# A change to a kernel

A Trainium2 kernel in raw Bass. Each change is traced through the code before it is run; then its result is given, and at the end why.

## The inputs

The reference program's inputs, by name, type and shape:

~~~text
L0_attn_x: float32 [1, 2048, 128]
L0_attn_kernel: float32 [3, 16, 128, 64]
L0_attn_WO: float32 [1, 1024, 128]
L0_ffn_W1: float32 [512, 128]
L0_ffn_b1: float32 [512]
L0_ffn_W2: float32 [128, 512]
L0_ffn_b2: float32 [128]
L1_attn_qkv_w: float32 [3072, 128]
L1_attn_out_w: float32 [128, 1024]
L1_attn_bias_p: float32 [16, 1, 1]
L1_attn_bias_a: float32 [16, 1, 1]
L1_attn_rope_freqs: float32 [32]
L1_ffn_Wr: float32 [128, 8]
L1_ffn_br: float32 [8]
L1_ffn_ln_g: float32 [128]
L1_ffn_ln_b: float32 [128]
L1_ffn_W1: float32 [8, 128, 512]
L1_ffn_b1: float32 [8, 512]
L1_ffn_W2: float32 [8, 512, 128]
L1_ffn_b2: float32 [8, 128]
~~~

## The kernel

This version passes the check below. Parts that the changes do not touch are left out, as marked.

~~~python
import concourse.bass as bass
from concourse import mybir
from contextlib import ExitStack
F32 = mybir.dt.float32
F16 = mybir.dt.float16
BF16 = mybir.dt.bfloat16
ALU = mybir.AluOpType
ACT = mybir.ActivationFunctionType
AX = mybir.AxisListType
P = 128
D = 128
S = 2048
H = 16
DH = 64
NT = S // P
QC = 512
NC = S // QC
NCH = H * NC
NS = NT // 2
# ... lines 20 to 25 stand in the diff
RING = 6
LAG = 2
ROUND = 12582912.0
LINE = 2 * S
SEGS = P // H
# ... lines 31 to 35 left out
class Memory:
    def __init__(self, nc, ctx):
        self.nc, self.ctx = nc, ctx
    def sb(self, name, shape, dt=F32):
        return self.ctx.enter_context(self.nc.sbuf_tensor(name, shape, dt))
    def ps(self, name, shape, dt=F32):
        return self.ctx.enter_context(self.nc.psum_tensor(name, shape, dt))
    def sem(self, name):
        return self.ctx.enter_context(self.nc.semaphore(name))
def flat(ap):
    return ap.rearrange("p a b -> p (a b)")
def constants_stage(nc, k, x):
    with ExitStack() as ctx:
        m = Memory(nc, ctx)
        zeroed, made, loaded = m.sem("c_zeroed"), m.sem("c_made"), m.sem("c_loaded")
        block = ctx.enter_context(nc.Block())
        @block.sync
        def _(sp):
            sp.dma_start(k.x[:, :, :], x.rearrange("a (t p) m -> p (a t) m", p=P)).then_inc(loaded, 16)
            sp.wait_ge(loaded, 16)
        @block.gpsimd
        def _(pool):
            nc.gpsimd.memset(k.ident[:, :], 0.0).then_inc(zeroed, 1)
            nc.gpsimd.memset(k.ones[:, :], 1.0)
            pool.wait_ge(zeroed, 1)
            nc.gpsimd.affine_select(out=k.ident[:, :], in_=k.ident[:, :], compare_op=ALU.not_equal, fill=1.0,
                                    base=0, pattern=[[-1, P]], channel_multiplier=1).then_inc(made, 1)
            pool.wait_ge(made, 1)
            nc.gpsimd.tensor_copy(k.ident16[:, :], k.ident[:, :])
def layernorm_stage(nc, k, tag, src, dst, dstT, affine=None):
    with ExitStack() as ctx:
        m = Memory(nc, ctx)
        stats, mv = m.sb(tag + "stats", [P, NT, 6]), m.sb(tag + "mv", [P, NT, 2])
        std, rstd = m.sb(tag + "std", [P, NT]), m.sb(tag + "rstd", [P, NT])
        tp = m.ps(tag + "tp", [P, 4, 4, P])
        stats_done, mv_done, var_done = m.sem(tag + "stats_done"), m.sem(tag + "mv_done"), m.sem(tag + "var_done")
        std_done, rstd_done, tile_done = m.sem(tag + "std_done"), m.sem(tag + "rstd_done"), m.sem(tag + "tile_done")
        turned, copied, scaled = m.sem(tag + "turned"), m.sem(tag + "copied"), m.sem(tag + "scaled")
        block = ctx.enter_context(nc.Block())
        @block.vector
        def _(ve):
# ... lines 77 to 88 left out
            for t in range(NT):
# ... lines 90 to 93 left out
                else:
                    gain, shift, _ = affine
# ... lines 96 to 101 left out
        def _(pe):
            for t in range(NT):
                pe.wait_ge(tile_done, t + 1)
                nc.tensor.transpose(tp[:, t // 4, t % 4, :], dst[:, t, :], k.ident[:, :]).then_inc(turned, 1)
        @block.scalar
        def _(act):
            act.wait_ge(var_done, 1)
            nc.scalar.activation(std[:, :], std[:, :], ACT.Sqrt).then_inc(std_done, 1)
            for g in range(4):
                act.wait_ge(turned, 4 * g + 4)
                nc.scalar.activation(dstT[:, 4 * g * P:4 * (g + 1) * P], flat(tp[:, g, :, :]), ACT.Copy)\
                   .then_inc(copied, 1)
def ternary_ffn_stage(nc, k, t_in, gate, w0, w0_loaded):
    with ExitStack() as ctx:
        m = Memory(nc, ctx)
        W1, b1, W2, b2 = (t_in["L0_ffn_" + name] for name in ("W1", "b1", "W2", "b2"))
        Wqkv, Wo = t_in["L1_attn_qkv_w"], t_in["L1_attn_out_w"]
        NW = 3 * H * DH // P
        NG = (NW + H) // 4
        w = m.sb("tf_w", [P, 2, FF])
        mag = m.sb("tf_mag", [P, 2, FF])
        part, scale = m.sb("tf_part", [P, 2]), m.sb("tf_scale", [P, 2])
# ... lines 124 to 127 left out
        room = flat(k.va[:, :, :])
        hT = room[:, 0:FT * S].rearrange("p (j s) -> p j s", j=FT)
        raw = room[:, FT * S:FT * S + NW * D].rearrange("p (t m) -> p t m", m=D)
        out2 = room[:, FT * S + NW * D:FT * S + NW * D + 2 * H * DH].rearrange("p (h a d) -> p h a d", h=H, a=2)
        pos = k.room[:, 2 * S:3 * S].bitcast(mybir.dt.int32)
        ang, turns = flat(k.acc[:, :, :]), flat(gate[:, :, :])
        freq = m.sb("tf_freq", [P, 1])
        hi, lo = m.sb("tf_hi", [P, 6]), m.sb("tf_lo", [P, 6])
# ... lines 136 to 147 stand in the diff
        block = ctx.enter_context(nc.Block())
        @block.sync
        def _(sp):
            sp.dma_start(w[:, 0, :].rearrange("p (j m) -> p j m", m=D),
                         W1.rearrange("(j p) m -> p j m", p=P)).then_inc(loaded, 16)
            sp.dma_start(w[:, 1, :], W2).then_inc(loaded, 16)
            sp.dma_start(bias1[:, :], b1.rearrange("(j p) -> p j", p=P),
                         allow_slow_non_contiguous=True).then_inc(loaded, 16)
            sp.dma_start(bias2[:, :], b2.rearrange("(a d) -> a d", a=1)).then_inc(loaded, 16)
            for q in range(P // 32):
                sp.dma_start(freq[32 * q:32 * q + 32, :], t_in["L1_attn_rope_freqs"].rearrange("(d a) -> d a", a=1),
                             allow_slow_non_contiguous=True).then_inc(freq_loaded, 16)
            for dst, src in ((k.slope, t_in["L1_attn_bias_p"]), (k.rate, t_in["L1_attn_bias_a"])):
                sp.dma_start(dst[:, :], bass.AP(src.tensor, src.offset, [[1, H], [0, P // H], [1, 1]]),
                             allow_slow_non_contiguous=True).then_inc(slopes_loaded, 16)
# ... lines 163 to 170 stand in the diff
        @block.scalar
        def _(act):
            act.wait_ge(loaded, 64)
            for i in range(2):
                nc.scalar.activation(mag[:, i, :], w[:, i, :], ACT.Abs).then_inc(mags, 1)
            for i in range(2):
                act.wait_ge(turned, i + 1)
                nc.scalar.activation(wT[:, i, :], ps[:, 1 + i, :], ACT.Copy).then_inc(copied, 1)
            for j in range(FT):
                for c in range(NC):
                    n = NC * j + c
                    act.wait_ge(up, n + 1)
                    nc.scalar.activation(hT[:, j, c * QC:(c + 1) * QC], ps[:, n % 4, :], ACT.Gelu,
                                         bias=bias1[:, j:j + 1]).then_inc(act_done, 1)
# ... lines 185 to 189 left out
            for g in range(NG):
                act.wait_ge(w_turned, g + 1)
                n = 4 * g
                if n < NW:
                    i, at = n // 8, (n % 8) * P
                    dst = k.w1[:, i, at:at + 4 * P]
                else:
                    dst = flat(k.wo1[:, n - NW:n - NW + 4, :])
                nc.scalar.activation(dst, ps[:, g % 4, :], ACT.Copy).then_inc(w_copied, 1)
# ... lines 199 to 205 left out
        def _(ve):
            done = 0
            def link(ins):
                nonlocal done
                done += 1
                ins.then_inc(chain, 1)
                ve.wait_ge(chain, done)
# ... lines 213 to 256 left out
        def _(pe):
# ... lines 258 to 284 left out
            for q in range(NT):
# ... lines 286 to 289 left out
                last = nc.tensor.matmul(o, k.ones[0:1, 0:P], bias2[:, :], start=False, stop=True)
# ... lines 291 to 297 left out
def start_weight_loads(nc, k, w, W, Wo, loaded):
    with nc.Block() as block:
        @block.sync
        def _(sp):
            for i in range(3):
                sp.dma_start(w[:, i, :].rearrange("p (h d) -> p h d", h=H),
                             W[i].rearrange("h m d -> m h d")).then_inc(loaded, 16)
            for half in range(2):
                sp.dma_start(k.wo[half * DH:(half + 1) * DH, :, :],
                             Wo[0].rearrange("(d h) m -> d h m", h=H)).then_inc(loaded, 16)
# ... lines 308 to 310 left out
def qkv_stage(nc, k, layer, w, rope=None):
    rotate = rope is not None
    with ExitStack() as ctx:
# ... lines 314 to 319 left out
        NB = 4
        ps = m.ps(g + "ps", [P, NB, 1024])
        oh, ol = m.sb(g + "oh", [P, 2, S], F16), m.sb(g + "ol", [P, 2, S], F16)
        t1 = m.sb(g + "t1", [P, 3, 1024]) if rotate else None
        t2 = m.sb(g + "t2", [P, 3, 1024]) if rotate else None
        chain, turned, peaked = m.sem(g + "chain"), m.sem(g + "turned"), m.sem(g + "peaked")
        job, high, low, stored = m.sem(g + "job"), m.sem(g + "high"), m.sem(g + "low"), [m.sem(g + "stored0"), m.sem(g + "stored1")]
# ... lines 327 to 332 stand in the diff
        @block.sync
        def _(sp):
            if layer == 0:
                sp.wait_ge(line_done, 1)
                sp.dma_start(k.bias_line.rearrange("h (s i) -> (h s) i", i=SEG), k.line[:, :]).then_inc(line_stored, 16)
            for n in range(2 * (H // 2)):
                pr, i = divmod(n, 2)
                sp.wait_ge(high, NV + 2 * n + 2)
                sp.wait_ge(low, NV + 2 * n + 2)
                sp.dma_start(k.qk_high[i, pr], oh[:, n % 2, :]).then_inc(stored[n % 2], 16)
                sp.dma_start(k.qk_low[i, pr], ol[:, n % 2, :]).then_inc(stored[n % 2], 16)
            for b in range(2):
                sp.wait_ge(stored[b], 32 * (H // 2))
            if layer == 0:
                sp.wait_ge(line_stored, 16)
        @block.vector
        def _(ve):
            done = 0
            def link(ins):
                nonlocal done
                done += 1
                ins.then_inc(chain, 1)
                ve.wait_ge(chain, done)
            if layer == 0:
                ve.wait_ge(turned, 1)
                link(nc.vector.reduce_max(peak[:, :], ps[0:6, 0, 0:P], AX.X))
                link(nc.vector.tensor_scalar(peak[:, :], peak[:, :], PEAK_MIN, None, ALU.max))
                nc.vector.tensor_scalar(diag[:, :], k.ident[0:6, 0:6], peak[:, 0:1], None, ALU.mult).then_inc(scaled, 1)
# ... lines 361 to 387 left out
            for j, (pr, i, half) in enumerate(pairs):
# ... lines 389 to 408 left out
                nc.vector.tensor_tensor(ol[:, b, sl], ps[:, n % NB, :], oh[:, b, sl], ALU.subtract).then_inc(low, 1)
# ... lines 410 to 416 left out
        def _(act):
            for n in range(NV):
                act.wait_ge(job, n + 1)
                nc.scalar.activation(k.va[:, n, 0:512], ps[:, n % NB, 0:512], ACT.Copy).then_inc(high, 1)
            for j, (pr, i, half) in enumerate(pairs):
# ... lines 422 to 425 left out
                if rotate:
                    act.wait_ge(rot, j + 1)
                    src = t1[:, j % 3, :]
                else:
# ... lines 430 to 438 stand in the diff
                    nc.gpsimd.tensor_tensor(t1[:, j % 3, :], t1[:, j % 3, :], t2[:, j % 3, :], ALU.add)\
                      .then_inc(rot, 1)
            else:
                pool.wait_ge(sloped, 1)
                nc.gpsimd.tensor_scalar(k.line[:, :], k.line[:, :], k.slope[:, 0:1], None, ALU.mult).then_inc(line_done, 1)
        @block.tensor
        def _(pe):
            if layer == 0:
                nc.tensor.transpose(ps[0:6, 0, 0:P], k.amax[:, :], k.ident[:, :]).then_inc(turned, 1)
                pe.wait_ge(scaled, 1)
                nc.tensor.matmul(ps[:, 1, 0:6], k.ones[0:6, 0:P], diag[:, :], start=True, stop=True).then_inc(peaked, 1)
                pe.wait_ge(wready, 1)
            for n in range(NV):
# ... lines 452 to 454 left out
                for c in range(2):
                    last = nc.tensor.matmul(ps[:, n % NB, c * 512:(c + 1) * 512], k.xnT[:, n * P:(n + 1) * P],
                                            w[:, 2, c * 512:(c + 1) * 512], start=True, stop=True)
                last.then_inc(job, 1)
            pe.wait_ge(wready, 2 if rotate else 3)
            for j, (pr, i, half) in enumerate(pairs):
                if rotate:
# ... lines 462 to 466 left out
                    for c in range(2):
                        q0 = half * 1024 + c * 512
                        for u, mat in enumerate((w, wsw)):
                            last = nc.tensor.matmul(ps[:, 2 * (j % 2) + u, c * 512:(c + 1) * 512],
# ... lines 471 to 482 left out
def attention_stage(nc, k, layer, bias=False):
    with ExitStack() as ctx:
# ... lines 485 to 495 left out
        prob = k.room[:, :].rearrange("p (r w) -> p r w", r=RING)
# ... lines 497 to 503 left out
        ones_set, loaded = m.sem(g + "ones_set"), m.sem(g + "loaded")
# ... lines 505 to 507 left out
        st_ready, exp_done, added = m.sem(g + "st_ready"), m.sem(g + "exp_done"), m.sem(g + "added")
# ... lines 509 to 514 left out
        block = ctx.enter_context(nc.Block())
# ... lines 516 to 519 left out
        def _(sp):
            for h in range(H):
                if h >= 1:
                    sp.wait_ge(loaded, 16 * loads * h)
                if h >= 2:
                    sp.wait_ge(st_read, NS * NC * (h - 1))
                at = slice((h % 2) * S, (h % 2 + 1) * S)
                pr, half = h // 2, slice((h % 2) * DH, (h % 2 + 1) * DH)
                for low in (slice(0, DH), slice(DH, P)):
                    sp.dma_start(qh[low, at], k.qk_high[0, pr][half, :]).then_inc(loaded, 16)
                    sp.dma_start(kh[low, at], k.qk_high[1, pr][half, :]).then_inc(loaded, 16)
                    sp.dma_start(ql[low, at], k.qk_low[0, pr][half, :]).then_inc(loaded, 16)
                    sp.dma_start(kl[low, at], k.qk_low[1, pr][half, :]).then_inc(loaded, 16)
                if bias:
                    sp.dma_start(tab[:, h % 2, :], k.bias_rows(h)).then_inc(loaded, 16)
# ... lines 535 to 743 left out
        def _(pool):
# ... lines 745 to 750 left out
            for n in range(NCH):
# ... lines 752 to 754 left out
                for s in range(1, pool_adds + 1):
                    step = NS * n + s
                    pool.wait_ge(exp_done, step + 1)
                    first = prob[:, (step - 1) % RING, :] if s == 1 else t
                    if s >= 2:
                        pool.wait_ge(summed, pool_adds * n + s - 1)
                    nc.gpsimd.tensor_tensor(t, first, prob[:, step % RING, :], ALU.add).then_inc(summed, 1)
                pool.wait_ge(summed, pool_adds * (n + 1))
                nc.gpsimd.tensor_tensor(t[:, 0:QC], t[:, 0:QC], t[:, QC:2 * QC], ALU.add).then_inc(folded, 1)
def combine_stage(nc, k, layer, gate, out=None):
    with ExitStack() as ctx:
        m = Memory(nc, ctx)
        prod, summed, stored = m.sem(f"m{layer}_prod"), m.sem(f"m{layer}_sum"), m.sem(f"m{layer}_stored")
        block = ctx.enter_context(nc.Block())
        @block.vector
        def _(ve):
            for t in range(NT):
                nc.vector.tensor_tensor(k.acc[:, t, :], k.acc[:, t, :], gate[:, t, :], ALU.mult).then_inc(prod, 1)
            for t in range(NT):
                ve.wait_ge(prod, t + 1)
                nc.vector.tensor_tensor(k.x[:, t, :], k.x[:, t, :], k.acc[:, t, :], ALU.add).then_inc(summed, 1)
        if out is not None:
            @block.sync
            def _(sp):
                o = out.rearrange("a (t p) m -> p (a t) m", p=P)
                for q in range(4):
# ... lines 781 to 843 stand in the diff
            def link(ins):
                nonlocal done
                done += 1
                ins.then_inc(chain, 1)
# ... lines 848 to 979 stand in the diff
    with ExitStack() as ctx:
        m = Memory(nc, ctx)
        k = Shared()
        k.x = m.sb("x", [P, NT, D])
        k.room = m.sb("room", [P, RING * 2 * QC])
        k.xn = k.room[:, 0:NT * D].rearrange("p (t d) -> p t d", d=D)
        k.xnT = k.room[:, NT * D:NT * D + S]
        k.acc = m.sb("acc", [P, NT, D])
        k.gate = m.sb("gate", [P, NT, D])
        k.va = m.sb("va", [P, NT, H * DH])
        k.wo = m.sb("wo", [P, H, D])
# ... lines 991 to 996 stand in the diff
        k.qk_low = nc.dram_tensor("qk_low", (2, H // 2, P, S), F16, kind="Internal").ap()
        k.bias_line = nc.dram_tensor("bias_line", (H, LINE), F32, kind="Internal").ap()
        def bias_rows(h):
            rows = bass.AP(k.bias_line.tensor, 0, [[LINE, H], [1, P], [1, BW]])
            return rows[bass.ds(h, 1)].rearrange("a p w -> (a p) w")
        k.bias_rows = bias_rows
        with (nc.sbuf_tensor("w1", [P, 3, H * DH], F32) as w1, nc.sbuf_tensor("wo1", [P, H, D], F32) as wo1,
              nc.sbuf_tensor("rope", [P, 2, S], F32) as table):
            k.w1, k.wo1, k.table = w1, wo1, table
            with nc.sbuf_tensor("w0", [P, 3, H * DH], F32) as w, nc.semaphore("w0_loaded") as w_loaded:
                constants_stage(nc, k, t["L0_attn_x"])
                start_weight_loads(nc, k, w, t["L0_attn_kernel"], t["L0_attn_WO"], w_loaded)
                layernorm_stage(nc, k, "n0_", k.x, k.xn, k.xnT)
                ternary_ffn_stage(nc, k, t, k.gate, w, w_loaded)
                qkv_stage(nc, k, 0, w)
# ... lines 1012 to 1018 stand in the diff
_INS = ['L0_attn_x', 'L0_attn_kernel', 'L0_attn_WO', 'L0_ffn_W1', 'L0_ffn_b1', 'L0_ffn_W2', 'L0_ffn_b2',
        'L1_attn_qkv_w', 'L1_attn_out_w', 'L1_attn_bias_p', 'L1_attn_bias_a', 'L1_attn_rope_freqs',
        'L1_ffn_Wr', 'L1_ffn_br', 'L1_ffn_ln_g', 'L1_ffn_ln_b', 'L1_ffn_W1', 'L1_ffn_b1', 'L1_ffn_W2', 'L1_ffn_b2']
def kernel(**inputs):
# ... lines 1023 to 1036 left out
~~~

## The check

Each version is built for the chip and then run in the instruction-level simulator with its race detector on. The run must end, and the outputs must be finite and agree with the reference within bounds. A version can fail by a data race, a semaphore race, a deadlock, NaN or inf, wrong values, a read of memory that it has not written, or a refusal by the build. The simulator fills memory that was never written with NaN and refuses most reads of bytes that still belong to an earlier tile. The race detector takes semaphore waits and drains, with what follows from them, as order. Queue order serves between TensorE's matmuls and transposes, except in the row-tile case below; on another engine it does not order a compute instruction's write after an earlier compute instruction's read, whatever the distance. It also counts as data races, when nothing orders them, two engines on one PSUM bank and 32-partition quadrant, reads included; two matmuls from different row tiles of one tiling mode into one bank and quadrant; and two Pool instructions in which different Q7 cores both read or both write the same 16 partitions, the cores being counted from each operand's start partition. A wait on an engine's compute instruction covers its earlier compute instructions. Most reads of SBUF or PSUM bytes last written under another tensor's name are refused, padding included.

## Change 1, to the kernel above

~~~diff
--- before.py
+++ after.py
@@ -20,6 +20,7 @@
 FF = 512
 FT = FF // P
 NE = 8
+TL = NT + NE - 1
 LN_EPS = 1e-05
 PEAK_MIN = 1e-15
 MAXROW = P
@@ -136,12 +137,14 @@
         place, segment = m.sb("tf_place", [P, 1]), m.sb("tf_segment", [P, 1])
         placei = m.sb("tf_placei", [P, 1], mybir.dt.int32)
         linei = m.sb("tf_linei", [P, SEG], mybir.dt.int32)
+        blank = m.sb("tf_blank", [P, D])
         ps = m.ps("tf_ps", [P, 8, 512])
         raw_loaded, out_loaded, freq_loaded, slopes_loaded = (m.sem("tf_raw_loaded"), m.sem("tf_out_loaded"),
                                                               m.sem("tf_freq_loaded"), m.sem("tf_slopes_loaded"))
         positions, reduced, sines, lined, logged = (m.sem("tf_positions"), m.sem("tf_reduced"), m.sem("tf_sines"),
                                                     m.sem("tf_lined"), m.sem("tf_logged"))
         w_turned, w_copied = m.sem("tf_w_turned"), m.sem("tf_w_copied")
+        blanked, cleared = m.sem("tf_blanked"), m.sem("tf_cleared")
         loaded, mags, summed, scaled = m.sem("tf_loaded"), m.sem("tf_mags"), m.sem("tf_summed"), m.sem("tf_scaled")
         chain, turned, copied = m.sem("tf_chain"), m.sem("tf_turned"), m.sem("tf_copied")
         up, act_done, down, gated = m.sem("tf_up"), m.sem("tf_act"), m.sem("tf_down"), m.sem("tf_gated")
@@ -163,8 +166,13 @@
             sp.dma_start(raw[:, :, :], Wqkv.rearrange("(t p) m -> p t m", p=P)).then_inc(raw_loaded, 16)
             for half in range(2):
                 sp.dma_start(out2[:, :, half, :], Wo.rearrange("m (h d) -> m h d", h=H)).then_inc(out_loaded, 16)
+            sp.wait_ge(blanked, 1)
+            sp.dma_start(k.sorted_in.rearrange("(i p) d -> p i d", p=P),
+                         blank[:, :].unsqueeze(1).broadcast_to([P, TL, D])).then_inc(cleared, 16)
+            sp.wait_ge(cleared, 16)
         @block.gpsimd
         def _(pool):
+            nc.gpsimd.memset(blank[:, :], 0.0).then_inc(blanked, 1)
             nc.gpsimd.iota(pos, pattern=[[1, S]], base=0, channel_multiplier=0).then_inc(positions, 1)
             nc.gpsimd.iota(placei[:, :], pattern=[[1, 1]], base=0, channel_multiplier=1).then_inc(positions, 1)
             nc.gpsimd.iota(linei[:, :], pattern=[[1, SEG]], base=-(S - 1), channel_multiplier=0).then_inc(positions, 1)
@@ -327,6 +335,7 @@
         wready, scaled = m.sem(g + "wready"), m.sem(g + "scaled")
         prod, rot = m.sem(g + "prod"), m.sem(g + "rot")
         sloped, line_done, line_stored = m.sem(g + "sloped"), m.sem(g + "line_done"), m.sem(g + "line_stored")
+        gathered = m.sem(g + "gathered") if rotate else None
         NV = NT
         pairs = [(pr, i, half) for pr in range(H // 2) for i in range(2) for half in range(2)]
         block = ctx.enter_context(nc.Block())
@@ -430,9 +439,17 @@
                     act.wait_ge(job, n + 1)
                     src = ps[:, n % NB, :]
                 nc.scalar.activation(oh[:, b, half * 1024:(half + 1) * 1024], src, ACT.Copy).then_inc(high, 1)
+            if rotate:
+                act.wait_ge(gathered, 16 * NT)
+                for q in range(NT):
+                    nc.scalar.activation(k.gate[:, q, :], k.gate[:, q, :], ACT.Silu, scale=k.prob[:, q:q + 1])
         @block.gpsimd
         def _(pool):
             if rotate:
+                for q in range(NT):
+                    nc.gpsimd.indirect_dma_start(k.gate[:, q, :], None, k.sorted_out[:, :],
+                                                 bass.IndirectOffsetOnAxis(ap=k.spot[:, q:q + 1], axis=0))\
+                      .then_inc(gathered, 16)
                 nc.gpsimd.tensor_copy(flat(k.wo[:, :, :]), flat(k.wo1[:, :, :]))
                 for j in range(len(pairs)):
                     pool.wait_ge(prod, 2 * j + 2)
@@ -781,63 +798,82 @@
                     sp.wait_ge(summed, 4 * q + 4)
                     sp.dma_start(o[:, 4 * q:4 * q + 4, :], k.x[:, 4 * q:4 * q + 4, :]).then_inc(stored, 16)
                 sp.wait_ge(stored, 64)
-def experts_stage(nc, k, t):
+def experts_stage(nc, k, t, fetched):
     with ExitStack() as outer:
         mo = Memory(nc, outer)
-        nT = mo.sb("ex_nT", [D, S])
-        onehot = mo.sb("ex_onehot", [P, NT, NE])
-        oneT, oneT16 = mo.sb("ex_oneT", [NE, S]), mo.sb("ex_oneT16", [NE, S], F16)
-        prob = mo.sb("ex_prob", [P, NT])
+        tiles = mo.sb("ex_tiles", [P, TL], mybir.dt.int32)
+        hot = mo.sb("ex_hot", [NE, TL])
         w1 = mo.sb("ex_w1", [D, NE, FF])
-        w2 = flat(k.va[:, :, :])[:, 2 * (NE + FT) * QC:2 * (NE + FT) * QC + FT * NE * D]
-        w2 = w2.rearrange("p (j e d) -> p j e d", j=FT, e=NE)
-        gain, shift = mo.sb("ex_gain", [P, D]), mo.sb("ex_shift", [P, D])
-        affine_loaded, weights_loaded = mo.sem("ex_affine_loaded"), mo.sem("ex_weights_loaded")
-        def start_loads(sp):
+        scattered, weights_loaded = mo.sem("ex_scattered"), mo.sem("ex_weights_loaded")
+        w2 = flat(k.va[:, :, :])[:, 0:FT * NE * D].rearrange("p (j e d) -> p j e d", j=FT, e=NE)
+        route_stage(nc, k, t, tiles, hot, w1, w2, scattered, weights_loaded)
+        expert_tiles_stage(nc, k, t, tiles, hot, w1, w2, scattered, weights_loaded, fetched)
+def route_stage(nc, k, t, tiles, hot, w1, w2, scattered, weights_loaded):
+    with ExitStack() as ctx:
+        m = Memory(nc, ctx)
+        wr, br = m.sb("rt_w", [D, NE]), m.sb("rt_b", [P, NE])
+        gain, shift = m.sb("rt_gain", [P, D]), m.sb("rt_shift", [P, D])
+        stats, mv = m.sb("rt_stats", [P, NT, 6]), m.sb("rt_mv", [P, NT, 2])
+        std, rstd = m.sb("rt_std", [P, NT]), m.sb("rt_rstd", [P, NT])
+        logit, rank = m.sb("rt_logit", [P, NT, NE]), m.sb("rt_rank", [P, NT, NE])
+        ranki = m.sb("rt_ranki", [P, NT, NE], mybir.dt.int32)
+        e, top = m.sb("rt_e", [P, NT, NE]), m.sb("rt_top", [P, NT])
+        onehot = m.sb("rt_onehot", [P, NT, NE])
+        before = m.sb("rt_before", [P, 2, 2 * NT, NE])
+        ends = m.sb("rt_ends", [P, 2, 2 * NE])
+        counti = m.sb("rt_counti", [P, TL], mybir.dt.int32)
+        count, owner = m.sb("rt_count", [P, TL]), m.sb("rt_owner", [P, TL])
+        reached = m.sb("rt_reached", [P, TL, NE])
+        namei, name = m.sb("rt_namei", [NE, 1], mybir.dt.int32), m.sb("rt_name", [NE, 1])
+        spot = m.sb("rt_spot", [P, NT])
+        tri = m.sb("rt_tri", [P, P])
+        ps = m.ps("rt_ps", [P, NT, NE])
+        pos = m.ps("rt_pos", [P, NT, NE])
+        tot = m.ps("rt_tot", [P, NE])
+        loaded, affine_loaded, made, counted, chain = (m.sem("rt_loaded"), m.sem("rt_affine"), m.sem("rt_made"),
+                                                       m.sem("rt_counted"), m.sem("rt_chain"))
+        shifted, exped, added, ranked = m.sem("rt_shifted"), m.sem("rt_exped"), m.sem("rt_added"), m.sem("rt_ranked")
+        stats_done, mv_done, var_done = m.sem("rt_stats_done"), m.sem("rt_mv_done"), m.sem("rt_var_done")
+        std_done, placed, tile_done, scaled = (m.sem("rt_std_done"), m.sem("rt_placed"), m.sem("rt_tile_done"),
+                                               m.sem("rt_scaled"))
+        block = ctx.enter_context(nc.Block())
+        @block.sync
+        def _(sp):
+            sp.dma_start(wr[:, :], t["L1_ffn_Wr"]).then_inc(loaded, 16)
+            sp.dma_start(br[:, :], t["L1_ffn_br"].partition_broadcast(P)).then_inc(loaded, 16)
             sp.dma_start(gain[:, :], t["L1_ffn_ln_g"].partition_broadcast(P)).then_inc(affine_loaded, 16)
             sp.dma_start(shift[:, :], t["L1_ffn_ln_b"].partition_broadcast(P)).then_inc(affine_loaded, 16)
             sp.dma_start(w1[:, :, :], t["L1_ffn_W1"].rearrange("e m f -> m e f")).then_inc(weights_loaded, 16)
             for j in range(FT):
                 sp.dma_start(w2[:, j, :, :], t["L1_ffn_W2"][:, j * P:(j + 1) * P, :].rearrange("e f d -> f e d"))\
                   .then_inc(weights_loaded, 16)
-        router_stage(nc, k, t, onehot, oneT, oneT16, prob, start_loads)
-        layernorm_stage(nc, k, "n2_", k.xn, k.acc, nT, affine=(gain[:, :], shift[:, :], affine_loaded))
-        expert_products_stage(nc, k, t, nT, onehot, oneT, oneT16, prob, w1, w2, weights_loaded)
-def router_stage(nc, k, t, onehot, oneT, oneT16, prob, start_loads):
-    with ExitStack() as ctx:
-        m = Memory(nc, ctx)
-        wr, br = m.sb("rt_w", [D, NE]), m.sb("rt_b", [1, NE])
-        logit, rank = m.sb("rt_logit", [P, NT, NE]), m.sb("rt_rank", [P, NT, NE])
-        ranki = m.sb("rt_ranki", [P, NT, NE], mybir.dt.int32)
-        e, top = m.sb("rt_e", [P, NT, NE]), m.sb("rt_top", [P, NT])
-        ps = m.ps("rt_ps", [P, NT, NE])
-        tp = m.ps("rt_tp", [NE, 4, 512])
-        loaded, made, counted, chain = m.sem("rt_loaded"), m.sem("rt_made"), m.sem("rt_counted"), m.sem("rt_chain")
-        shifted, exped, chosen, turned, copied = (m.sem("rt_shifted"), m.sem("rt_exped"), m.sem("rt_chosen"),
-                                                  m.sem("rt_turned"), m.sem("rt_copied"))
-        block = ctx.enter_context(nc.Block())
-        @block.sync
-        def _(sp):
-            sp.dma_start(wr[:, :], t["L1_ffn_Wr"]).then_inc(loaded, 16)
-            sp.dma_start(br[:, :], t["L1_ffn_br"].rearrange("(a e) -> a e", a=1)).then_inc(loaded, 16)
-            start_loads(sp)
         @block.gpsimd
         def _(pool):
             nc.gpsimd.iota(ranki[:, :, :], pattern=[[0, NT], [-1, NE]], base=NE, channel_multiplier=0)\
               .then_inc(counted, 1)
+            nc.gpsimd.iota(counti[:, :], pattern=[[1, TL]], base=0, channel_multiplier=0).then_inc(counted, 1)
+            nc.gpsimd.iota(namei[:, :], pattern=[[1, 1]], base=0, channel_multiplier=1).then_inc(counted, 1)
+            nc.gpsimd.affine_select(out=tri[:, :], in_=k.ones[:, :], compare_op=ALU.is_gt, fill=0.0,
+                                    base=0, pattern=[[1, P]], channel_multiplier=-1).then_inc(counted, 1)
+            nc.gpsimd.memset(before[:, :, 0:NT, :], 0.0).then_inc(counted, 1)
+            nc.gpsimd.memset(ends[:, :, 0:NE], 0.0).then_inc(counted, 1)
+            pool.wait_ge(placed, 1)
+            for q in range(NT):
+                pool.wait_ge(tile_done, q + 1)
+                nc.gpsimd.indirect_dma_start(k.sorted_in[:, :], bass.IndirectOffsetOnAxis(ap=k.spot[:, q:q + 1], axis=0),
+                                             k.acc[:, q, :], None).then_inc(scattered, 16)
         @block.tensor
         def _(pe):
             pe.wait_ge(loaded, 32)
             for q in range(NT):
-                nc.tensor.matmul(ps[:, q, :], k.xnT[:, q * P:(q + 1) * P], wr[:, :], start=(q == 0), stop=False,
-                                 skip_group_check=True)
-                last = nc.tensor.matmul(ps[:, q, :], k.ones[0:1, 0:P], br[:, :], start=False, stop=True,
-                                        skip_group_check=True)
+                last = nc.tensor.matmul(ps[:, q, :], k.xnT[:, q * P:(q + 1) * P], wr[:, :], start=True, stop=True)
             last.then_inc(made, 1)
-            pe.wait_ge(chosen, 1)
-            for q in range(NT):
-                last = nc.tensor.transpose(tp[:, q // 4, (q % 4) * P:(q % 4 + 1) * P], onehot[:, q, :], k.ident[:, :])
-            last.then_inc(turned, 1)
+            pe.wait_ge(counted, 6)
+            pe.wait_ge(added, 1)
+            nc.tensor.matmul(tot[:, :], k.ones[:, :], before[:, 0, 2 * NT - 1, :], start=True, stop=True)
+            nc.tensor.matmul(flat(pos[:, :, :]), tri[:, :], flat(onehot[:, :, :]), start=True, stop=False)
+            nc.tensor.matmul(flat(pos[:, :, :]), k.ones[:, :], flat(before[:, 0, NT - 1:2 * NT - 1, :]),
+                             start=False, stop=True).then_inc(ranked, 1)
         @block.vector
         def _(ve):
             done = 0
@@ -848,132 +884,210 @@
                 ve.wait_ge(chain, done)
             def over(ap):
                 return ap.unsqueeze(2).broadcast_to([P, NT, NE])
+            for q in range(NT):
+                nc.vector.bn_stats(stats[:, q, :], k.xn[:, q, :]).then_inc(stats_done, 1)
+            for q in range(NT):
+                ve.wait_ge(stats_done, q + 1)
+                nc.vector.bn_aggr(mv[:, q, :], stats[:, q, :]).then_inc(mv_done, 1)
+            ve.wait_ge(mv_done, NT)
+            nc.vector.tensor_scalar(std[:, :], mv[:, :, 1], LN_EPS, None, ALU.add).then_inc(var_done, 1)
+            ve.wait_ge(counted, 6)
+            link(nc.vector.tensor_copy(rank[:, :, :], ranki[:, :, :]))
+            link(nc.vector.tensor_copy(count[:, :], counti[:, :]))
+            link(nc.vector.tensor_copy(name[:, :], namei[:, :]))
             ve.wait_ge(made, 1)
-            link(nc.vector.tensor_copy(logit[:, :, :], ps[:, :, :]))
+            ve.wait_ge(loaded, 32)
+            link(nc.vector.tensor_tensor(logit[:, :, :], ps[:, :, :], br[:, :].unsqueeze(1).broadcast_to([P, NT, NE]),
+                                         ALU.add))
             link(nc.vector.tensor_reduce(top[:, :], logit[:, :, :], AX.X, ALU.max))
             nc.vector.tensor_tensor(e[:, :, :], logit[:, :, :], over(top[:, :]), ALU.subtract).then_inc(shifted, 1)
-            ve.wait_ge(counted, 1)
-            link(nc.vector.tensor_copy(rank[:, :, :], ranki[:, :, :]))
             link(nc.vector.tensor_tensor(logit[:, :, :], logit[:, :, :], over(top[:, :]), ALU.is_ge))
             link(nc.vector.tensor_tensor(logit[:, :, :], logit[:, :, :], rank[:, :, :], ALU.mult))
             link(nc.vector.tensor_reduce(top[:, :], logit[:, :, :], AX.X, ALU.max))
-            nc.vector.tensor_tensor(onehot[:, :, :], logit[:, :, :], over(top[:, :]), ALU.is_equal).then_inc(chosen, 1)
+            link(nc.vector.tensor_tensor(onehot[:, :, :], logit[:, :, :], over(top[:, :]), ALU.is_equal))
+            link(nc.vector.tensor_copy(before[:, 1, NT:2 * NT, :], onehot[:, :, :]))
+            for i, back in enumerate((1, 2, 4, 8)):
+                src, dst = before[:, (i + 1) % 2, :, :], before[:, i % 2, :, :]
+                if back == 1:
+                    src = before[:, 1, :, :]
+                link(nc.vector.tensor_tensor(dst[:, NT:2 * NT, :], src[:, NT:2 * NT, :],
+                                             src[:, NT - back:2 * NT - back, :], ALU.add))
+            nc.vector.tensor_copy(before[:, 0, NT:2 * NT, :], before[:, 1, NT:2 * NT, :]).then_inc(added, 1)
+            ve.wait_ge(std_done, 1)
+            link(nc.vector.reciprocal(rstd[:, :], std[:, :]))
+            ve.wait_ge(ranked, 1)
+            link(nc.vector.tensor_scalar(ends[:, 0, NE:2 * NE], tot[:, :], 1.0 / P,
+                                         (P - 1.0) / P - 0.5 + 0.5 / P, ALU.mult, ALU.add))
+            link(nc.vector.tensor_scalar(ends[:, 0, NE:2 * NE], ends[:, 0, NE:2 * NE], ROUND, ROUND,
+                                         ALU.add, ALU.subtract))
+            for i, back in enumerate((1, 2, 4)):
+                src, dst = ends[:, i % 2, :], ends[:, (i + 1) % 2, :]
+                link(nc.vector.tensor_tensor(dst[:, NE:2 * NE], src[:, NE:2 * NE], src[:, NE - back:2 * NE - back],
+                                             ALU.add))
+            first = ends[:, 1, NE - 1:2 * NE - 1].unsqueeze(1).broadcast_to([P, NT, NE])
+            link(nc.vector.scalar_tensor_tensor(logit[:, :, :], first, float(P), pos[:, :, :], ALU.mult, ALU.add))
+            link(nc.vector.tensor_tensor(logit[:, :, :], logit[:, :, :], onehot[:, :, :], ALU.mult))
+            link(nc.vector.tensor_reduce(spot[:, :], logit[:, :, :], AX.X, ALU.add))
+            nc.vector.tensor_copy(k.spot[:, :], spot[:, :]).then_inc(placed, 1)
+            ve.wait_ge(affine_loaded, 32)
+            for q in range(NT):
+                nc.vector.tensor_scalar(k.acc[:, q, :], k.xn[:, q, :], mv[:, q, 0:1], rstd[:, q:q + 1],
+                                        ALU.subtract, ALU.mult).then_inc(scaled, 1)
+                ve.wait_ge(scaled, 2 * q + 1)
+                nc.vector.tensor_tensor(k.acc[:, q, :], k.acc[:, q, :], gain[:, :], ALU.mult).then_inc(scaled, 1)
+                ve.wait_ge(scaled, 2 * q + 2)
+                nc.vector.tensor_tensor(k.acc[:, q, :], k.acc[:, q, :], shift[:, :], ALU.add).then_inc(tile_done, 1)
+            last = ends[:, 1, NE:2 * NE].unsqueeze(1).broadcast_to([P, TL, NE])
+            link(nc.vector.tensor_tensor(reached[:, :, :], count[:, :].unsqueeze(2).broadcast_to([P, TL, NE]), last,
+                                         ALU.is_ge))
+            link(nc.vector.tensor_reduce(owner[:, :], reached[:, :, :], AX.X, ALU.add))
+            link(nc.vector.tensor_scalar(owner[:, :], owner[:, :], NE - 1.0, None, ALU.min))
+            link(nc.vector.tensor_copy(tiles[:, :], owner[:, :]))
+            link(nc.vector.tensor_scalar(hot[:, :], owner[0:NE, :], name[:, 0:1], None, ALU.is_equal))
             ve.wait_ge(exped, 1)
-            link(nc.vector.tensor_reduce(prob[:, :], e[:, :, :], AX.X, ALU.add))
-            link(nc.vector.reciprocal(prob[:, :], prob[:, :]))
+            link(nc.vector.tensor_reduce(k.prob[:, :], e[:, :, :], AX.X, ALU.add))
+            link(nc.vector.reciprocal(k.prob[:, :], k.prob[:, :]))
         @block.scalar
         def _(act):
+            act.wait_ge(var_done, 1)
+            nc.scalar.activation(std[:, :], std[:, :], ACT.Sqrt).then_inc(std_done, 1)
             act.wait_ge(shifted, 1)
             nc.scalar.activation(e[:, :, :], e[:, :, :], ACT.Exp).then_inc(exped, 1)
-            act.wait_ge(turned, 1)
-            for c in range(4):
-                nc.scalar.activation(oneT[:, c * 512:(c + 1) * 512], tp[:, c, :], ACT.Copy).then_inc(copied, 1)
-                nc.scalar.activation(oneT16[:, c * 512:(c + 1) * 512], tp[:, c, :], ACT.Copy).then_inc(copied, 1)
-def expert_products_stage(nc, k, t, nT, onehot, oneT, oneT16, prob, w1, w2, weights_loaded):
+def expert_tiles_stage(nc, k, t, tiles, hot, w1, w2, scattered, weights_loaded, fetched):
     with ExitStack() as ctx:
         m = Memory(nc, ctx)
         b1, b2 = m.sb("ep_b1", [NE, FF]), m.sb("ep_b2", [NE, D])
-        pick = m.sb("ep_pick", [NE, NE, P], F16)
-        room = flat(k.va[:, :, :])
-        masked = room[:, 0:2 * NE * QC].rearrange("p (b e q) -> p b e q", b=2, e=NE)
-        hT = room[:, 2 * NE * QC:2 * (NE + FT) * QC].rearrange("p (b j q) -> p b j q", b=2, j=FT)
-        mk = m.ps("ep_mk", [P, 2, QC])
-        up = m.ps("ep_up", [P, 2, QC])
-        dn = m.ps("ep_dn", [P, 2, 512])
-        bb = m.ps("ep_bb", [P, 512])
-        loaded, picked, spread, maskd = m.sem("ep_loaded"), m.sem("ep_picked"), m.sem("ep_spread"), m.sem("ep_masked")
-        up_done, relu_done, dn_done, sum_done = m.sem("ep_up"), m.sem("ep_relu"), m.sem("ep_dn"), m.sem("ep_sum")
-        biased, chain, gated = m.sem("ep_biased"), m.sem("ep_chain"), m.sem("ep_gated")
-        y = k.acc
+        b1t = m.sb("ep_b1t", [P, FT, TL])
+        room = flat(k.va[:, :, :])[:, FT * NE * D:]
+        xs = room[:, 0:TL * D].rearrange("p (i d) -> p i d", d=D)
+        xsT = room[:, TL * D:2 * TL * D].rearrange("p (i q) -> p i q", q=P)
+        ys = room[:, 2 * TL * D:3 * TL * D].rearrange("p (i d) -> p i d", d=D)
+        hT = room[:, 3 * TL * D:3 * TL * D + 2 * FF].rearrange("p (b j q) -> p b j q", b=2, j=FT)
+        w1i = m.sb("ep_w1i", [P, 2, FF])
+        tp = m.ps("ep_tp", [P, 2, 4, P])
+        up = m.ps("ep_up", [P, 2, FT, P])
+        dn = m.ps("ep_dn", [P, 2, 4, D])
+        bt = m.ps("ep_bt", [P, FT, TL])
+        loaded, xs_loaded, turned, xs_copied = (m.sem("ep_loaded"), m.sem("ep_xs_loaded"), m.sem("ep_turned"),
+                                                m.sem("ep_xs_copied"))
+        spread, b1_copied, up_done = m.sem("ep_spread"), m.sem("ep_b1_copied"), m.sem("ep_up_done")
+        w1_picked = m.sem("ep_w1_picked")
+        relu_act, relu_dve, dn_done, y_copied = (m.sem("ep_relu_act"), m.sem("ep_relu_dve"), m.sem("ep_dn_done"),
+                                                 m.sem("ep_y_copied"))
         block = ctx.enter_context(nc.Block())
+        NG = (TL + 3) // 4
+        def members(g):
+            return range(4 * g, min(4 * g + 4, TL))
         @block.sync
         def _(sp):
             sp.dma_start(b1[:, :], t["L1_ffn_b1"]).then_inc(loaded, 16)
             sp.dma_start(b2[:, :], t["L1_ffn_b2"]).then_inc(loaded, 16)
+            sp.wait_ge(scattered, 16 * NT)
+            for g in range(NG):
+                a, b = 4 * g, members(g)[-1] + 1
+                sp.dma_start(xs[:, a:b, :], k.sorted_in[a * P:b * P, :].rearrange("(i p) d -> p i d", p=P))\
+                  .then_inc(xs_loaded, 16)
+                if g % 2 == 1 or g == NG - 1:
+                    sp.wait_ge(xs_loaded, 16 * (g + 1))
+            for g in range(NG):
+                a, b = 4 * g, members(g)[-1] + 1
+                sp.wait_ge(y_copied, g + 1)
+                sp.dma_start(k.sorted_out[a * P:b * P, :].rearrange("(i p) d -> p i d", p=P), ys[:, a:b, :])\
+                  .then_inc(fetched, 16)
+            sp.wait_ge(fetched, 16 * NG)
         @block.tensor
         def _(pe):
-            pe.wait_ge(picked, 1)
-            def masks(c):
-                for e in range(NE):
-                    n = NE * c + e
-                    if n >= 2:
-                        pe.wait_ge(maskd, n - 1)
-                    nc.tensor.matmul(mk[:, n % 2, :], pick[:, e, :], oneT16[:, c * QC:(c + 1) * QC],
-                                     start=True, stop=True).then_inc(spread, 1)
-            masks(0)
             pe.wait_ge(loaded, 32)
+            for j in range(FT):
+                last = nc.tensor.matmul(bt[:, j, :], b1[:, j * P:(j + 1) * P], hot[:, :], start=True, stop=True)
+            last.then_inc(spread, 1)
+            owners = [pe.value_load(tiles[0:1, i:i + 1], min_val=0, max_val=NE - 1) for i in range(TL)]
+            def turn(g):
+                if g % 2 == 0:
+                    pe.wait_ge(xs_loaded, 16 * min(g + 2, NG))
+                if g >= 2:
+                    pe.wait_ge(xs_copied, g - 1)
+                for i in members(g):
+                    last = nc.tensor.transpose(tp[:, g % 2, i % 4, :], xs[:, i, :], k.ident[:, :])
+                last.then_inc(turned, 1)
+            def upward(i):
+                if i % 4 == 0:
+                    pe.wait_ge(xs_copied, i // 4 + 1)
+                pe.wait_ge(w1_picked, i + 1)
+                if i >= 2:
+                    pe.wait_ge(relu_act, i - 1)
+                    pe.wait_ge(relu_dve, i - 1)
+                for j in range(FT):
+                    last = nc.tensor.matmul(up[:, i % 2, j, :], w1i[:, i % 2, j * P:(j + 1) * P], xsT[:, i, :],
+                                            start=True, stop=True)
+                last.then_inc(up_done, 1)
+            def downward(i):
+                g = i // 4
+                o = dn[:, g % 2, i % 4, :]
+                if i % 4 == 0 and g >= 2:
+                    pe.wait_ge(y_copied, g - 1)
+                nc.tensor.matmul(o, hot[:, i:i + 1].broadcast_to([NE, P]), b2[:, :], start=True, stop=False)
+                pe.wait_ge(relu_act, i + 1)
+                pe.wait_ge(relu_dve, i + 1)
+                for j in range(FT):
+                    w = w2[:, j, bass.ds(owners[i], 1), :].rearrange("p a d -> p (a d)")
+                    last = nc.tensor.matmul(o, hT[:, i % 2, j, :], w, start=False, stop=(j == FT - 1))
+                last.then_inc(dn_done, 1)
+            turn(0)
             pe.wait_ge(weights_loaded, 16 * (1 + FT))
-            for c in range(NC):
-                pe.wait_ge(maskd, NE * (c + 1))
-                for j in range(FT):
-                    n = FT * c + j
-                    if n >= 2:
-                        pe.wait_ge(relu_done, n - 1)
-                    nc.tensor.matmul(up[:, n % 2, :], b1[:, j * P:(j + 1) * P], oneT[:, c * QC:(c + 1) * QC],
-                                     start=True, stop=False)
-                    for e in range(NE):
-                        last = nc.tensor.matmul(up[:, n % 2, :], w1[:, e, j * P:(j + 1) * P], masked[:, c % 2, e, :],
-                                                start=False, stop=(e == NE - 1))
-                    last.then_inc(up_done, 1)
-                if c + 1 < NC:
-                    masks(c + 1)
-                pe.wait_ge(relu_done, FT * (c + 1))
-                for q in range(4):
-                    n = 4 * c + q
-                    if n >= 1:
-                        pe.wait_ge(sum_done, n)
-                    nc.tensor.matmul(bb[:, 0:D], oneT[:, n * P:(n + 1) * P], b2[:, :], start=True, stop=True)
-                    for half in range(2):
-                        for j in range(FT):
-                            last = nc.tensor.matmul(
-                                dn[:, half, :], hT[:, c % 2, j, q * P:(q + 1) * P],
-                                w2[:, j, 4 * half:4 * half + 4, :].rearrange("p e d -> p (e d)"),
-                                start=(j == 0), stop=(j == FT - 1))
-                    last.then_inc(dn_done, 1)
+            for i in range(TL):
+                if i % 4 == 0 and i // 4 + 1 < NG:
+                    turn(i // 4 + 1)
+                upward(i)
+                if i >= 1:
+                    downward(i - 1)
+            downward(TL - 1)
+        @block.gpsimd
+        def _(pool):
+            pool.wait_ge(weights_loaded, 16 * (1 + FT))
+            for i in range(TL):
+                owner = pool.value_load(tiles[0:1, i:i + 1], min_val=0, max_val=NE - 1)
+                if i >= 2:
+                    pool.wait_ge(up_done, i - 1)
+                nc.gpsimd.tensor_copy(w1i[:, i % 2, :], w1[:, bass.ds(owner, 1), :].rearrange("p a f -> p (a f)"))                  .then_inc(w1_picked, 1)
+        @block.scalar
+        def _(act):
+            act.wait_ge(spread, 1)
+            nc.scalar.activation(b1t[:, :, :], bt[:, :, :], ACT.Copy).then_inc(b1_copied, 1)
+            act.wait_ge(b1_copied, 1)
+            def copy_x(g):
+                act.wait_ge(turned, g + 1)
+                n = len(members(g))
+                nc.scalar.activation(xsT[:, 4 * g:4 * g + n, :], tp[:, g % 2, 0:n, :], ACT.Copy).then_inc(xs_copied, 1)
+            copy_x(0)
+            for i in range(TL):
+                if i % 4 == 0 and i // 4 + 1 < NG:
+                    copy_x(i // 4 + 1)
+                act.wait_ge(up_done, i + 1)
+                if i >= 2:
+                    act.wait_ge(dn_done, i - 1)
+                for j in range(2):
+                    last = nc.scalar.activation(hT[:, i % 2, j, :], up[:, i % 2, j, :], ACT.Relu,
+                                                bias=b1t[:, j, i:i + 1])
+                last.then_inc(relu_act, 1)
         @block.vector
         def _(ve):
-            nc.vector.tensor_copy(pick[:, :, :], k.ident[0:NE, 0:NE].unsqueeze(2).broadcast_to([NE, NE, P]))\
-              .then_inc(picked, 1)
-            def mask(c):
-                for e in range(NE):
-                    n = NE * c + e
-                    ve.wait_ge(spread, n + 1)
-                    nc.vector.tensor_tensor(masked[:, c % 2, e, :], mk[:, n % 2, :], nT[:, c * QC:(c + 1) * QC],
-                                            ALU.mult).then_inc(maskd, 1)
-            mask(0)
-            done = 0
-            for c in range(NC):
-                if c + 1 < NC:
-                    if c >= 1:
-                        ve.wait_ge(up_done, FT * c)
-                    mask(c + 1)
-                for q in range(4):
-                    n = 4 * c + q
-                    ve.wait_ge(dn_done, n + 1)
-                    nc.vector.tensor_copy(y[:, n, :], bb[:, 0:D]).then_inc(chain, 1)
-                    done += 1
-                    for e in range(NE):
-                        ve.wait_ge(chain, done)
-                        ins = nc.vector.scalar_tensor_tensor(
-                            y[:, n, :], dn[:, e // 4, (e % 4) * D:(e % 4 + 1) * D], onehot[:, n, e:e + 1],
-                            y[:, n, :], ALU.mult, ALU.add)
-                        if e < NE - 1:
-                            ins.then_inc(chain, 1)
-                            done += 1
-                        else:
-                            ins.then_inc(sum_done, 1)
-        @block.scalar
-        def _(act):
-            for c in range(NC):
-                if c >= 2:
-                    act.wait_ge(dn_done, 4 * (c - 1))
-                for j in range(FT):
-                    n = FT * c + j
-                    act.wait_ge(up_done, n + 1)
-                    nc.scalar.activation(hT[:, c % 2, j, :], up[:, n % 2, :], ACT.Relu).then_inc(relu_done, 1)
-            for n in range(NT):
-                act.wait_ge(sum_done, n + 1)
-                nc.scalar.activation(k.gate[:, n, :], y[:, n, :], ACT.Silu, scale=prob[:, n:n + 1]).then_inc(gated, 1)
+            ve.wait_ge(b1_copied, 1)
+            def copy_y(g):
+                ve.wait_ge(dn_done, members(g)[-1] + 1)
+                n = len(members(g))
+                nc.vector.tensor_copy(ys[:, 4 * g:4 * g + n, :], dn[:, g % 2, 0:n, :]).then_inc(y_copied, 1)
+            for i in range(TL):
+                ve.wait_ge(up_done, i + 1)
+                if i >= 2:
+                    ve.wait_ge(dn_done, i - 1)
+                for j in range(2, FT):
+                    last = nc.vector.tensor_scalar(hT[:, i % 2, j, :], up[:, i % 2, j, :], b1t[:, j, i:i + 1], 0.0,
+                                                   ALU.add, ALU.max)
+                last.then_inc(relu_dve, 1)
+                if i % 4 == 0 and i >= 4:
+                    copy_y(i // 4 - 1)
+            copy_y(NG - 1)
 class Shared:
     pass
 def build(nc, t, out):
@@ -991,6 +1105,9 @@
         k.sscale = m.sb("sscale", [P, 2])
         k.slope, k.rate, k.line = m.sb("slope", [P, 1]), m.sb("rate", [P, 1]), m.sb("line", [P, SEG])
         k.amax = m.sb("amax", [P, 6])
+        k.spot, k.prob = m.sb("spot", [P, NT], mybir.dt.uint32), m.sb("prob", [P, NT])
+        k.sorted_in = nc.dram_tensor("sorted_in", (TL * P, D), F32, kind="Internal").ap()
+        k.sorted_out = nc.dram_tensor("sorted_out", (TL * P, D), F32, kind="Internal").ap()
         k.ident, k.ident16 = m.sb("ident", [P, P]), m.sb("ident16", [P, P], F16)
         k.ones = m.sb("ones", [P, P])
         k.qk_high = nc.dram_tensor("qk_high", (2, H // 2, P, S), F16, kind="Internal").ap()
@@ -1012,7 +1129,8 @@
             attention_stage(nc, k, 0)
             combine_stage(nc, k, 0, k.gate)
             layernorm_stage(nc, k, "n1_", k.x, k.xn, k.xnT)
-            experts_stage(nc, k, t)
+            with nc.semaphore("fetched") as fetched:
+                experts_stage(nc, k, t, fetched)
             qkv_stage(nc, k, 1, w1, rope=table)
         attention_stage(nc, k, 1, bias=True)
         combine_stage(nc, k, 1, k.gate, out)
~~~

### Trace

1. Hunks in order.
 - Constants: `TL = NT + NE - 1` = 23.
 - FFN stage: `blank`, semaphores `blanked` and `cleared`, a DMA zeroing `k.sorted_in`, and a Pool memset.
 - QKV stage: semaphore `gathered`, 16 indirect gathers into `k.gate`, 16 Silu instructions.
 - Experts: `tiles`, `hot`, `w1`, and `w2` moved to the front of `k.va`.
 - Route stage: layernorm, prefix sums, `ends`, `k.spot`, scatters, PSUM `ps`, `pos`, `tot`.
 - Expert tiles stage: `xs`, `xsT`, `ys`, `hT`, `w1i`, PSUM `tp`, `up`, `dn`, `bt`.
 - Build: `k.spot`, `k.prob`, `k.sorted_in`, `k.sorted_out`, semaphore `fetched`.

2. Clearing. The memset of `blank` increments `blanked`, SP waits 1, and the DMA writes 23 × 128 rows of `sorted_in`. The source repeats through a broadcast and the destination names each row once. `sp.wait_ge(cleared, 16)` closes it. Padding rows are therefore zeros, not NaN.

3. Prefix sums. Are the ping-pong halves right? `onehot` goes to half 1. back=1: half 1 to half 0. back=2: 0 to 1. back=4: 1 to 0. back=8: 0 to 1. The result is in half 1, and the copy to half 0 increments `added`. The lower 16 slots of both halves are zeroed under `counted`, which VectorE awaits at 6. TensorE reads rows NT-1..2NT-2 of half 0, the exclusive sum, and row 2NT-1 for the total. Each chained VectorE step is followed by its `link` wait. Correct.

4. Rounding. For count 0: 127/128 − 0.5 + 0.5/128 = 0.496, rounding to 0. Count 1 gives 0.504, so 1; count 128 gives 1.496, so 1; count 129 gives 1.504, so 2. `ends` goes half 0 to 1, 1 to 0, 0 to 1, and half 1 is read. At most 23 tiles are needed, since eight ceilings over 2048 tokens add up to at most 23. Positions stay below 2944.

5. Route PSUM. `ps` takes 512 B, `pos` 512 B and `tot` 32 B. Could they share a bank and collide? VectorE reads `ps` before the step that increments `added`; TensorE waits `added` before writing `tot` and `pos`; VectorE waits `ranked` before reading them. Even in a single bank the engines take turns. The `start=True` on `pos` may clear the bits under `tot`, but not its data, and `tot` has no later accumulating matmul. The `ps` matmuls are each a single closed group.

6. Operand legality. `logit` adds one PSUM input and one SBUF input; the `scalar_tensor_tensor` also has only `pos` in PSUM. Pool touches no PSUM. `k.spot` is written by a VectorE copy converting fp32 to uint32; Pool waits `placed` before its scatters, and each scatter waits `tile_done` q+1. Destination indices are unique: segment start plus exclusive rank.

7. Space in `k.va`: 4096 for `w2`, 3 × 2944 = 8832, and 1024 for `hT`, in all 13952 of 16384 floats. `w2`, `xs`, `xsT`, `ys` and `hT` are disjoint.

8. DMA chain. SP waits `scattered` 256 before loading `xs`. NG = 6. SP waits `xs_loaded` at 32, 64 and 96, and TensorE waits the same values at g = 0, 2, 4. Only full totals of the outstanding pair are awaited. The last group holds tiles 20..22, so the slices end at 23. The writes to `sorted_out` follow `y_copied` g+1, and SP waits `fetched` 96 before the stage ends; the layer-1 gathers come in a later block.

9. Progress. i=0: `turn(1)` is issued before `upward(0)`, and ScalarE `copy_x(1)` needs `turned` 2, which is met. `upward(0)` needs `xs_copied` 1 and `w1_picked` 1. i=2: TensorE waits `relu_act` 1 and `relu_dve` 1; Pool's third pick waits `up_done` 1. i=4: VectorE's `copy_y(0)` waits `dn_done` 4, from `downward(3)` issued after `upward(4)`. i=8: `downward(8)` waits `y_copied` 1. i=22: `downward(22)` ends, then `copy_y(5)` waits 23. No cycle appears.

10. PSUM of the tiles stage. `tp` takes 2 banks, with ScalarE reading g%2 while TensorE writes the other; `turn(g)` waits `xs_copied` g-1. `dn` takes 2 banks in the same pattern, with one closed accumulation group per slot. `bt` is read only after `spread`.

11. `up` is `[P, 2, FT, P]`: each index of the second dimension spans 4 × 128 × 4 = 2048 B, exactly one bank when aligned. Do its two readers stay apart? ScalarE runs `act.wait_ge(up_done, i + 1)` and then reads `up[:, i % 2, j, :]` for j in 0, 1. VectorE runs `ve.wait_ge(up_done, i + 1)` and then reads `up[:, i % 2, j, :]` for j in 2, 3. At i=0 both wait for `up_done` 1 and read bank 0 of `up`, bytes 0..1023 and 1024..2047, on all four quadrants.

12. Does any other wait order them? Before its read at i, ScalarE waits on `spread` and `b1_copied` once, and on `turned`, `up_done`, and `dn_done` i-1. VectorE waits on `b1_copied` once, `up_done` and `dn_done` i-1. `dn_done` i-1 covers `downward(i-2)`, which follows only the ReLUs of tile i-2. ScalarE never waits `relu_dve` and VectorE never waits `relu_act`, so the reads at tile i are unordered for all 23 tiles. If `up` were unaligned, the two halves would still share a bank for at least some parity unless the split fell on the boundary; `tp` before it fills exactly two banks. The Trainium skill's PSUM page says ScalarE-read with VectorE-read on one bank and quadrant collides, at disjoint columns too.

13. QKV additions. The gathers use `gathered` only, and ScalarE waits 256 before the Silu instructions; `k.prob` and `k.spot` were written in an earlier stage. Nothing there fails earlier than the tiles stage.

14. Weighing. Routing arithmetic, clearing, semaphores and progress hold. The one fault is the pair of unordered readers of each `up` bank, present on every schedule from tile 0. The forecast is a race report for a PSUM bank conflict between ScalarE and VectorE in `expert_tiles_stage`.

Verdict before the run: it fails with a data race (chance of passing: 4 in 100).

### Result

The version failed with a data race.

~~~text
PsumBankConflict: PSUM bank conflict (core 0): Activation READ(ep_up) and the earlier DVE READ(ep_up) both use PSUM bank 2, partitions 0-31, and nothing orders them: the earlier instruction is DVE instruction #1327 and engine Activation is only synchronized with DVE instructions through #1325.
Prior Instruction I-18601 : DVE TensorScalarPtr out=[dt.float32@va_set+13312:[[16384, 128], [1, 128]]] in=[dt.float32@ep_up_set+384:[[1024, 128], [1, 128]], dt.float32@ep_b1t_set+69:[[92, 128], [1, 1]], 0] op0=AluOpType.add reverse0=False op1=AluOpType.max reverse1=False apply_transpose=False is_tensor_scalar_addr=False is_scalar_tensor_tensor=False is_tensor_tensor_scan=False negate_second_output=False  update:S[ep_relu_dve]++1
Current Instruction I-18499 : ACT Activation wait:S[ep_up_done]>=1 out=[dt.float32@va_set+12928:[[16384, 128], [1, 128]]] in=[dt.float32@ep_up_set:[[1024, 128], [1, 128]], dt.float32@ep_b1t_set:[[92, 128], [1, 1]], 1, 0] func=ActivationFunctionType.Relu 
~~~

## Trying a fix

Steps 11 and 12 found it: in bank 2, `ep_up_set+384` is VectorE's j = 3 (#1327), `ep_up_set` ScalarE's j = 0, synchronized only through #1325. VectorE must await `relu_act`. A second unordered pair, `logit` read for `e` then overwritten by `ALU.is_ge`, gets a `shifted` wait.

~~~diff
--- before.py
+++ after.py
@@ -902,4 +902,5 @@
             link(nc.vector.tensor_reduce(top[:, :], logit[:, :, :], AX.X, ALU.max))
             nc.vector.tensor_tensor(e[:, :, :], logit[:, :, :], over(top[:, :]), ALU.subtract).then_inc(shifted, 1)
+            ve.wait_ge(shifted, 1)
             link(nc.vector.tensor_tensor(logit[:, :, :], logit[:, :, :], over(top[:, :]), ALU.is_ge))
             link(nc.vector.tensor_tensor(logit[:, :, :], logit[:, :, :], rank[:, :, :], ALU.mult))
@@ -1080,4 +1081,5 @@
             for i in range(TL):
                 ve.wait_ge(up_done, i + 1)
+                ve.wait_ge(relu_act, i + 1)
                 if i >= 2:
                     ve.wait_ge(dn_done, i - 1)
~~~

`relu_act` i+1 covers both ScalarE reads of tile i, so VectorE follows them. ScalarE returns to that bank only after `upward(i + 2)`, which awaits `relu_dve` i+1. ScalarE depends on VectorE only through `downward(i - 2)` and older copies, so no cycle forms. The `shifted` wait is met by VectorE itself. No space changes. The remaining risk is a fault in the gathers or the output values, which the stopped run had not reached. Chance of passing: 85 in 100.

The patched version passed the check.

The pass confirms the order between the two `up` readers. The patch cures the fault; it was not run on a chip. It gives up the overlap of both readers within a tile. "VectorE must await `relu_act`" is one choice: ScalarE could await `relu_dve` i+1. "Only through `downward(i - 2)`" is false: `upward(i)` also awaits `relu_dve` i-1. No message names the `logit` pair, which change 1's run passed without a report before it stopped in `expert_tiles_stage`; the `shifted` wait rests on the check's rule as worded, that queue order on VectorE does not order a write after an earlier read.

## Why change 1 failed

The rule is the check's, and the Trainium skill's page on PSUM supports it: two engines need order on one bank and quadrant, reads included. The old stage let only ScalarE read `up`, so no second reader needed a wait.

A chip would be harmed whenever the reads overlap, which the shared release makes likely: that page measured the pairing as `PSUM_COLLISION`, mostly with wrong data.

The trace in hindsight. Steps 11 and 12 decided it and hold. Bank 2 agrees with `tp` filling two banks first. Recounts hold: 4096 + 8832 + 1024 = 13952 floats, `hT` starting at 12928 as printed in the message, and `xs_loaded` waits of 32, 64 and 96. The patched version leaves the arithmetic, scatters and gathers of steps 2 to 8 and 13 as they were and adds one wait after the step that writes `e`, so its pass clears them under this check. Step 9's progress holds too with VectorE behind `relu_act`. The trace missed the unordered `logit` pair, which the failed run had passed without a report. The change moved the `link` on the copy into `rank`, which had stood between the read for `e` and the overwrite, to an earlier place.

To carry over. When a change splits the evacuation of a matmul result between ScalarE and VectorE, compute the bank and the 32-partition quadrants of each half; halves that share a bank and a quadrant need an order between the two readers, even at disjoint columns.
